# A change to a kernel

A Trainium2 kernel in raw Bass. Each change is traced through the code before it is run; then its result is given, and at the end why.

## The inputs

From the reference program:

~~~python
kernel_name = 'mk_flamingo_gated_d1_seqx_r4_1efb4c'
~~~

The reference program's inputs, by name, type and shape:

~~~text
x: float32 [8, 256, 512]
ctx_512: float32 [8, 256, 128]
g_xattn: float32 [1]
g_ffn: float32 [1]
L0_xattn_q_norm_w: float32 [512]
L0_xattn_k_norm_w: float32 [128]
L0_xattn_w_out: float32 [512, 512]
L0_ffn_A: float32 [64, 16, 512]
L0_ffn_B: float32 [64, 512, 16]
L0_ffn_W: float32 [512, 512]
L0_ffn_bias: float32 [512]
~~~

## The kernel

This version passes the check below. Parts that the changes do not touch are left out, as marked.

~~~python
import numpy as np
import concourse.bass as bass
from concourse import mybir
from contextlib import ExitStack
F32 = mybir.dt.float32
F32R = mybir.dt.float32r
BF16 = mybir.dt.bfloat16
ALU = mybir.AluOpType
ACT = mybir.ActivationFunctionType
AX = mybir.AxisListType
P = 128
BATCHES, SEQ, DIM = 8, 256, 512
TILES = SEQ // P
HEADS, KV = 16, 4
HD = DIM // HEADS
GROUP = HEADS // KV
CTX = KV * HD
CHUNKS = DIM // P
ADAPTERS, RANK, TOPK = 64, 16, 4
PER_CHUNK = P // RANK
ROUTES = ADAPTERS // PER_CHUNK
EPS = 1e-5
SCALE = HD ** -0.5
NEG = -1e30
LOWEST = -3.0e38
SHIFT_ROW = 3 * HD
CONST_COLS = {}
# ... lines 28 to 32 left out
N_CONST = _at
N_KEPT = CONST_COLS["mask"][1]
BANKS = 6
def _unit_order():
    u = [("F", "yT", 0), ("F", "yT", 1)]
    for v in range(4):
        u += [("A", "scores", 4 * v + k) for k in range(4)] + [("F", "vecs", v)]
    u += [("A", "maxT", 0), ("F", "ssq", 0), ("F", "normT", 0)]
    u += [("A", "st", n) for n in range(4)]
    u += [("F", "maskT", 0)] + [("F", "spread", v) for v in range(4)]
    u += [("A", "st", n) for n in range(4, 12)]
    u += [("A", "pv", 0), ("A", "pv", 1), ("N", "qkT", 0), ("N", "qkT", 1), ("N", "qkT", 2), ("F", "vsum", 0)]
    u += [("A", "pv", 2), ("A", "pv", 3), ("A", "proj", 0), ("A", "proj", 1)]
    return u
UNITS = _unit_order()
PLACE = {(kind, n): at for at, (_, kind, n) in enumerate(UNITS)}
def bank_of(kind, n):
    return PLACE[(kind, n)] % BANKS
def held_before(kind, n, here, before):
    at = PLACE[(kind, n)]
    for k in range(at - 1, -1, -1):
        if k % BANKS == at % BANKS and UNITS[k][0] in here:
            return (*UNITS[k], 0)
    for k in range(len(UNITS) - 1, -1, -1):
        if k % BANKS == at % BANKS and UNITS[k][0] in before:
            return (*UNITS[k], 1)
    return None
def build(nc, a):
    ctx = ExitStack()
    with ctx:
        def sb(name, shape, dt=F32):
            return ctx.enter_context(nc.sbuf_tensor(name, [P, *shape], dt))
        def sem(name):
            return ctx.enter_context(nc.semaphore(name))
        arena = (nc.sbuf_base + 31) // 32 * 32
        probs0 = sb("probs0", [KV, GROUP * P])
        probs1 = sb("probs1", [KV, 2, GROUP * P])
# ... lines 70 to 78 left out
        w_hi = {k: sb(f"w_{k}_hi", s, F32R) for k, s in w_shape.items()}
        w_lo = {k: sb(f"w_{k}_lo", s, F32R) for k, s in w_shape.items()}
# ... lines 81 to 109 left out
        r_rms = sb("r_rms", [TILES])
        inverse = sb("inverse", [DIM // HD])
        q_stack = sb("q_stack", [HEADS, SEQ], F32R)
        k_stack = sb("k_stack", [KV, SEQ], F32R)
        maxima = sb("maxima", [TILES * HEADS])
        minus_max = sb("minus_max", [P])
        yT_hi = sb("yT_hi", [CHUNKS, SEQ], F32R)
        yT_lo = sb("yT_lo", [CHUNKS, SEQ], F32R)
        vecs = sb("vecs", [ROUTES, SEQ])
        q_hi, q_lo = vecs[:, 0:CHUNKS, :], vecs[:, CHUNKS:ROUTES, :]
        k_hi, k_lo = roped[:, 0, 0:SEQ], roped[:, 0, SEQ:2 * SEQ]
        spread = sb("spread", [ROUTES, SEQ], BF16)
        ssqT = sb("ssqT", [SEQ])
# ... lines 123 to 128 left out
        v_hi = sb("v_hi", [SEQ], F32R)
        v_lo = sb("v_lo", [SEQ], F32R)
        qw_b = vecs[:, 4:6, :].rearrange("p a b -> p (a b)")
        kw_b = vecs[:, 6, 0:CTX]
        trig = ssqT[:, 0:2 * TILES * HD]
        stage = [x_out[:, :, :].rearrange("p a b -> p (a b)"),
                 spread[:, :, :].rearrange("p a b -> p (a b)").bitcast(F32)]
        banks = [ctx.enter_context(nc.psum_tensor(f"bank{k}", [P, 512], F32)) for k in range(BANKS)]
        acc = [ctx.enter_context(nc.psum_tensor(f"acc{t}", [P, 512], F32)) for t in range(TILES)]
        def bank(kind, n):
            return banks[bank_of(kind, n)]
        PER = dict(
            x_loaded=16, ctx_loaded=16, values_loaded=16, res_loaded=16, stacked=16 * 6 * KV, shift_stacked=32,
            x_out_free=32,
            yT_done=2, scores_done=16, vecs_done=4, ssq_done=1, maxT_done=1, normT_done=1, st_done=12,
            maskT_done=1, spread_done=4, pv_done=4, vsum_done=1, qkT_done=3, proj_done=2, acc_done=2,
            yT_hi_ready=2, vecs_ready=4, squared=4, ssqT_ready=1, minus_ready=1, exp_done=12, chosenT_ready=1,
            spread_ready=4, o_hi_ready=2, v_hi_ready=1, qk_hi_ready=3,
            yT_lo_ready=2, maxed=32, norms_taken=1, routed=1, stat_step=10, q_step=8, k_step=5, q_roped=2, k_roped=1, picked=4,
            vsum_ready=1, sums_taken=2, norm_step=4, quotient_ready=2, o_lo_ready=2, v_lo_ready=1, u_hi_ready=2, qk_lo_ready=3,
            x1_ready=2, y_step=4, rms_ready=1, var_ready=2, y_ready=2, out_ready=2, route_step=5,
            biased=1, masked=8, rooted=1, y_rooted=2, u_lo_ready=2)
        ONCE = ("const_loaded", "trig_loaded", "expand_loaded", "vectors_loaded", "gates_loaded", "w0_loaded",
                "w1_loaded", "w_hi_done", "w_lo_done", "tables", "gated", "constants", "expand_ready", "fills", "exponents")
        S = {k: sem(k) for k in (*PER, *ONCE)}
        def wait(eng, name, batch, done=None):
            eng.wait_ge(S[name], PER[name] * batch + (PER[name] if done is None else done))
        def settled_wait(eng, name, batch, done=None):
            value = PER[name] * batch + (PER[name] if done is None else done)
            if not isinstance(batch, int):
                value = eng.compute_val(value)
                eng.wait_ge(S[name], 1)
            eng.wait_ge(S[name], value)
        READ = {"yT": lambda n: ("yT_lo_ready", n + 1), "scores": lambda n: ("maxed", 2 * n + 2),
                "vecs": lambda n: ("squared", n + 1), "ssq": lambda n: ("ssqT_ready", 1),
                "maxT": lambda n: ("minus_ready", 1), "normT": lambda n: ("norms_taken", 1),
                "st": lambda n: ("exp_done", n + 1), "maskT": lambda n: ("chosenT_ready", 1),
                "spread": lambda n: ("spread_ready", n + 1),
                "pv": lambda n: (("sums_taken", "quotient_ready")[n % 2], n // 2 + 1),
                "vsum": lambda n: ("v_lo_ready", 1), "qkT": lambda n: ("qk_lo_ready", n + 1),
                "proj": lambda n: ("x1_ready", n + 1)}
        AHEAD = {"A": 0, "F": -1, "N": 1}
        def tile_of(u):
            return (u, 0, 0) if u < KV else ((u - KV) // 2, 1 - (u - KV) % 2, 1)
        def chain(eng, name, batch):
            count = [0]
            def did(ins, last=False):
                count[0] += 1
                assert count[0] <= PER[name]
                ins.then_inc(S[name], 1)
            def settle():
                wait(eng, name, batch, count[0])
            return did, settle
        def halves(ap, s):
            return ap.rearrange("p (g n s d) -> p g n s d", g=KV, s=2, d=HD // 2)[:, :, :, s, :]
        def run(eng, step):
            step(-1, "N", "")
            step(0, "AN", "N")
            with eng.Fori(1, BATCHES - 1) as i:
                step(i, "FAN", "AN")
            step(BATCHES - 1, "FA", "FAN")
            step(BATCHES, "F", "FA")
        block = ctx.enter_context(nc.Block())
        @block.sync
        def _(sp):
            def load_values(b):
                sp.dma_start(values[:, :, :], a["ctx"][b].rearrange("(t p) c -> p t c", p=P)
                             ).then_inc(S["values_loaded"], 16)
            def load_res(b):
                sp.dma_start(x_res[:, :, :], a["x"][b].rearrange("(t p) c -> p t c", p=P)
                             ).then_inc(S["res_loaded"], 16)
            def step(i, here, before):
                if here == "N":
                    sp.dma_start(trig, a["const"][:, CONST_COLS["cos"][0]:CONST_COLS["sin"][1]]
                                 ).then_inc(S["trig_loaded"], 16)
                    sp.dma_start(qw_b, a["qw"].broadcast_to([P, DIM])).then_inc(S["vectors_loaded"], 16)
                    sp.dma_start(kw_b, a["kw"].broadcast_to([P, CTX])).then_inc(S["vectors_loaded"], 16)
                    sp.dma_start(const[:, :], a["const"][:, 0:N_KEPT]).then_inc(S["const_loaded"], 16)
                    sp.dma_start(gates[:, 0:1], a["g_x"].broadcast_to([P, 1])).then_inc(S["gates_loaded"], 16)
                    sp.dma_start(gates[:, 1:2], a["g_f"].broadcast_to([P, 1])).then_inc(S["gates_loaded"], 16)
                    sp.dma_start(gated_bias[:, :], a["bias"].broadcast_to([P, DIM])).then_inc(S["gates_loaded"], 16)
                    sp.dma_start(expand_f, a["const"][:, slice(*CONST_COLS["expand"])]
                                 ).then_inc(S["expand_loaded"], 16)
                if "A" in here:
                    if "A" in before:
                        wait(sp, "pv_done", i - 1)
                    load_values(i)
                    if "F" in here:
                        wait(sp, "biased", i - 1)
                        wait(sp, "y_ready", i - 1)
                    load_res(i)
                    wait(sp, "minus_ready", i)
                    for t in range(TILES):
                        sp.dma_start(q_stack[SHIFT_ROW:SHIFT_ROW + 1, :, t * P:(t + 1) * P].bitcast(F32),
                                     minus_max[t * HEADS:(t + 1) * HEADS, :]).then_inc(S["shift_stacked"], 16)
                if "N" in here:
                    wait(sp, "qk_lo_ready", i + 1)
                    for g in range(KV):
                        rows = slice(g * HD, (g + 1) * HD)
                        for part, (qs, ks) in enumerate(((q_hi, k_hi), (q_lo, k_hi), (q_hi, k_lo))):
                            to = slice(part * HD, (part + 1) * HD)
                            sp.dma_start(q_stack[to, g * GROUP:(g + 1) * GROUP, :].bitcast(F32), qs[rows]
                                         ).then_inc(S["stacked"], 16)
                            sp.dma_start(k_stack[to, g, :].bitcast(F32), ks[rows]).then_inc(S["stacked"], 16)
                if "F" in here:
                    for t in range(TILES):
                        wait(sp, "out_ready", i - 1, t + 1)
                        sp.dma_start(a["out"][i - 1][t * P:(t + 1) * P, :], x_out[:, t, :]
                                     ).then_inc(S["x_out_free"], 16)
            run(sp, step)
            wait(sp, "x_out_free", BATCHES)
        @block.tensor
        def _(pe):
            def step(i, here, before):
                def take(kind, n, implied=None):
                    held = held_before(kind, n, here, before)
                    if held:
                        stage_, k, m, ago = held
                        name, count = READ[k](m)
                        if name != implied:
                            wait(pe, name, i + AHEAD[stage_] - ago, count)
                    return bank(kind, n)
                def products(out, terms, name, first=True, last=True):
                    for k, (l, r) in enumerate(terms):
                        ins = nc.tensor.matmul(out, l, r, start=(first and k == 0),
                                               stop=(last and k == len(terms) - 1), skip_group_check=True)
                    if name:
                        ins.then_inc(S[name], 1)
                f, n = i - 1, i + 1
                def y_transposed(t):
                    wait(pe, "y_ready", f, t + 1)
                    ps = take("yT", t)
                    for c in range(CHUNKS):
                        ins = nc.tensor.transpose(ps[:, c * P:(c + 1) * P], scratch[:, t, c * P:(c + 1) * P], ident)
                    ins.then_inc(S["yT_done"], 1)
                def scores(u):
                    ps = take("scores", u)
                    t = u // (HEADS // 2)
                    for k in range(2):
                        h = 2 * (u % (HEADS // 2)) + k
                        ins = nc.tensor.matmul(ps[:, k * SEQ:(k + 1) * SEQ],
                                               q_stack[0:SHIFT_ROW, h, t * P:(t + 1) * P],
                                               k_stack[0:SHIFT_ROW, h // GROUP, :], start=True, stop=True)
                    ins.then_inc(S["scores_done"], 1)
                def adapter_vecs(v):
                    if v == 0:
                        pe.wait_ge(S["w_lo_done"], 6)
                        wait(pe, "yT_lo_ready", f)
                    ps = take("vecs", v, "yT_lo_ready")
                    for k in range(2):
                        cols = slice((2 * v + k) * P, (2 * v + k + 1) * P)
                        terms = [(w[:, c, cols], y[:, c, :]) for w, y in
                                 ((w_hi["a"], yT_hi), (w_lo["a"], yT_hi), (w_hi["a"], yT_lo)) for c in range(CHUNKS)]
                        products(ps[:, k * SEQ:(k + 1) * SEQ], terms, "vecs_done" if k else None)
                def squared_norms():
                    wait(pe, "squared", f)
                    ps = take("ssq", 0)
                    for parity in range(2):
                        for q in range(4):
                            ins = nc.tensor.matmul(ps[q * HD:(q + 1) * HD, 0:SEQ],
                                                   pick[:, parity * HD:(parity + 1) * HD],
                                                   squares[:, 2 * q + parity, :], start=(parity == 0),
                                                   stop=(parity == 1), skip_group_check=True)
                    ins.then_inc(S["ssq_done"], 1)
                def norms_transposed():
                    wait(pe, "ssqT_ready", f)
                    ps = take("normT", 0)
                    for t in range(TILES):
                        ins = nc.tensor.transpose(ps[:, t * P:(t + 1) * P], ssqT[:, t * P:(t + 1) * P], ident)
                    ins.then_inc(S["normT_done"], 1)
                def maxima_transposed():
                    wait(pe, "maxed", i)
                    ps = take("maxT", 0)
                    nc.tensor.transpose(ps[0:TILES * HEADS, 0:P], maxima[:, :], ident).then_inc(S["maxT_done"], 1)
                def base(t, start, end):
                    if t == 0 and start == 0:
                        pe.wait_ge(S["w_lo_done"], 8)
                    toks = slice(t * P, (t + 1) * P)
                    terms = [(y[:, c, toks], w[:, c, :]) for y, w in
                             ((yT_hi, w_hi["w"]), (yT_lo, w_hi["w"]), (yT_hi, w_lo["w"])) for c in range(CHUNKS)]
                    products(acc[t][:, :], terms[start:end], None, first=(start == 0), last=False)
                def scores_T(u):
                    if u == 0:
                        wait(pe, "shift_stacked", i)
                    ps = take("st", u)
                    g, kb, t = tile_of(u)
                    nc.tensor.matmul(ps[:, :], k_stack[0:SHIFT_ROW + 1, g, kb * P:(kb + 1) * P],
                                     q_stack[0:SHIFT_ROW + 1, g * GROUP:(g + 1) * GROUP, t * P:(t + 1) * P],
                                     start=True, stop=True).then_inc(S["st_done"], 1)
                def mask_transposed():
                    wait(pe, "routed", f)
                    ps = take("maskT", 0)[:, :].bitcast(BF16)
                    for t in range(TILES):
                        ins = nc.tensor.transpose(ps[:, t * P:(t + 1) * P], chosen[:, t, :], ident_bf[:, :])
                    ins.then_inc(S["maskT_done"], 1)
                def mask_spread(v):
                    if v == 0:
                        wait(pe, "chosenT_ready", f)
                        pe.wait_ge(S["w_lo_done"], 11)
                    ps = take("spread", v)
                    for k in range(2):
                        ins = nc.tensor.matmul(ps[:, k * SEQ:(k + 1) * SEQ], expand[:, 2 * v + k, :], chosenT[:, :],
                                               start=True, stop=True)
                    ins.then_inc(S["spread_done"], 1)
                def attend(u):
                    t, with_values = u // 2, u % 2
                    if u == 0:
                        wait(pe, "values_loaded", i)
                    if not with_values:
                        wait(pe, "masked", i, 4 * (t + 1))
                        wait(pe, "exp_done", i, (4, 12)[t])
                    ps = take("pv", u)
                    for kb in range(t + 1):
                        for g in range(KV):
                            pr = probs1[:, g, kb, :] if t else probs0[:, g, :]
                            l = values[:, kb, g * HD:(g + 1) * HD] if with_values else ones[:, :]
                            ins = nc.tensor.matmul(ps[g * HD:(g + 1) * HD, :], l, pr, start=(kb == 0),
                                                   stop=(kb == t), skip_group_check=True)
                    ins.then_inc(S["pv_done"], 1)
                def chosen_sum():
                    wait(pe, "vsum_ready", f)
                    ps = take("vsum", 0)
                    nc.tensor.matmul(ps[:, 0:SEQ], spread_sum, ssqT[:, :], start=True, stop=True
                                     ).then_inc(S["vsum_done"], 1)
                def qk_transposed(u):
                    if u < TILES:
                        wait(pe, "q_roped", n, u + 1)
                    else:
                        wait(pe, "k_roped", n)
                    ps = take("qkT", u)
                    for c in range(CHUNKS if u < TILES else TILES):
                        src = roped[:, u, c * P:(c + 1) * P] if u < TILES else k_rope[:, c, :]
                        ins = nc.tensor.transpose(ps[:, c * P:(c + 1) * P], src, ident)
                    ins.then_inc(S["qkT_done"], 1)
                def project(t):
                    pe.wait_ge(S["w_lo_done"], 2)
                    wait(pe, "o_hi_ready", i, t + 1)
                    ps = take("proj", t)
                    terms = [(o[:, t, c * P:(c + 1) * P], w[:, c, :]) for o, w in
                             ((o_hi, w_hi["o"]), (o_hi, w_lo["o"]), (o_lo, w_hi["o"])) for c in range(CHUNKS)]
                    products(ps[:, :], terms[:2 * CHUNKS], None, last=False)
                    wait(pe, "o_lo_ready", i, t + 1)
                    products(ps[:, :], terms[2 * CHUNKS:], "proj_done", first=False)
                def delta(t):
                    if t == 0:
                        pe.wait_ge(S["w_lo_done"], 11)
                        pe.wait_ge(S["x_out_free"], 32)
                    toks = slice(t * P, (t + 1) * P)
                    for k in range(2):
                        if t == 0:
                            wait(pe, "u_hi_ready", f, k + 1)
                        products(acc[t][:, :], [(u_hi[:, j, toks], w[:, j, :]) for w in (w_hi["b"], w_lo["b"])
                                                for j in range(4 * k, 4 * k + 4)], None, first=False, last=False)
                    if t == 0:
                        wait(pe, "u_lo_ready", f)
                    products(acc[t][:, :], [(u_lo[:, j, toks], w_hi["b"][:, j, :]) for j in range(ROUTES)],
                             "acc_done", first=False)
                if here == "N":
                    pe.wait_ge(S["const_loaded"], 16)
                    pe.wait_ge(S["constants"], 1)
                    pe.wait_ge(S["fills"], 5)
                F, A, N = "F" in here, "A" in here, "N" in here
                if F:
                    y_transposed(0)
                    y_transposed(1)
                if A:
                    wait(pe, "stacked", i)
                for v in range(4):
                    if A:
                        for k in range(4):
                            scores(4 * v + k)
                    if F:
                        adapter_vecs(v)
# ... lines 402 to 408 left out
                    base(1, 0, 4)
                    norms_transposed()
                if A:
                    for u in range(4):
                        scores_T(u)
                if F:
                    base(1, 4, 12)
                if F:
                    if not A:
                        pe.wait_ge(S["expand_ready"], 1)
                    mask_transposed()
                    for v in range(4):
                        mask_spread(v)
                if A:
                    for u in range(4, 12):
                        scores_T(u)
                    attend(0)
# ... lines 426 to 428 left out
                        qk_transposed(u)
                if F:
                    chosen_sum()
                if A:
                    attend(2)
                    attend(3)
                if A:
                    project(0)
                    project(1)
                if F:
                    delta(0)
                    delta(1)
            run(pe, step)
        @block.scalar
        def _(act):
            def load_x(n):
                nc.scalar.dma_start(x_next[:, :, :], a["x"][n].rearrange("(t p) c -> p t c", p=P)
                                    ).then_inc(S["x_loaded"], 16)
                nc.scalar.dma_start(ctx_next[:, :, :], a["ctx"][n].rearrange("(t p) c -> p t c", p=P)
                                    ).then_inc(S["ctx_loaded"], 16)
            def load_weights(c):
                if c >= 2:
                    act.wait_ge(S["w_lo_done"], c - 1)
                nc.scalar.dma_start(stage[c % 2], a["weights"][c]).then_inc(S[f"w{c % 2}_loaded"], 16)
            def split_hi(c):
                act.wait_ge(S[f"w{c % 2}_loaded"], 16 * (c // 2 + 1))
                nc.scalar.copy(w_part(w_hi, c), stage[c % 2]).then_inc(S["w_hi_done"], 1)
            def step(i, here, before):
                f, n = i - 1, i + 1
                def exponentials(u):
                    g, kb, t = tile_of(u)
                    to = probs1[:, g, kb, :] if t else probs0[:, g, :]
                    wait(act, "st_done", i, u + 1)
                    nc.scalar.activation(to, bank("st", u)[:, :], ACT.Exp).then_inc(S["exp_done"], 1)
                def quotient_hi(t):
                    wait(act, "quotient_ready", i, t + 1)
                    nc.scalar.copy(o_hi[:, t, :], scratch[:, 1, :]).then_inc(S["o_hi_ready"], 1)
                if here == "N":
                    load_x(0)
                    load_weights(0)
                    load_weights(1)
                    act.wait_ge(S["gates_loaded"], 48)
                    nc.scalar.activation(gates[:, :], gates[:, :], ACT.Tanh).then_inc(S["gated"], 1)
                    split_hi(0)
                    split_hi(1)
                elif "N" in here:
                    wait(act, "k_roped", i)
                    load_x(n)
                if here == "AN":
                    act.wait_ge(S["expand_loaded"], 16)
                    nc.scalar.copy(expand[:, :, :].rearrange("p j c -> p (j c)"), expand_f
                                   ).then_inc(S["expand_ready"], 1)
                    for c in range(2, 12):
                        load_weights(c)
                        if c > 2:
                            split_hi(c - 1)
                    split_hi(11)
                if "F" in here:
                    for t in range(TILES):
                        wait(act, "yT_done", f, t + 1)
                        nc.scalar.copy(yT_hi[:, :, t * P:(t + 1) * P],
                                       bank("yT", t)[:, :].rearrange("p (c q) -> p c q", c=CHUNKS)
                                       ).then_inc(S["yT_hi_ready"], 1)
                    for v in range(4):
                        ps = bank("vecs", v)[:, :].rearrange("p (k t) -> p k t", k=2)
                        wait(act, "vecs_done", f, v + 1)
                        nc.scalar.copy(vecs[:, 2 * v:2 * v + 2, :], ps).then_inc(S["vecs_ready"], 1)
                        nc.scalar.activation(squares[:, 2 * v:2 * v + 2, :], ps, ACT.Square).then_inc(S["squared"], 1)
                    wait(act, "ssq_done", f)
                    nc.scalar.copy(ssqT[:, :], bank("ssq", 0)[:, 0:SEQ]).then_inc(S["ssqT_ready"], 1)
                if "A" in here:
                    wait(act, "maxT_done", i)
                    nc.scalar.mul(minus_max[0:TILES * HEADS, :].bitcast(F32R), bank("maxT", 0)[0:TILES * HEADS, 0:P],
                                  -1.0).then_inc(S["minus_ready"], 1)
                    for u in range(4):
                        exponentials(u)
                if "F" in here:
                    wait(act, "maskT_done", f)
                    nc.scalar.copy(chosenT[:, :], bank("maskT", 0)[:, :].bitcast(BF16)[:, 0:SEQ]
                                   ).then_inc(S["chosenT_ready"], 1)
                    for v in range(4):
                        wait(act, "spread_done", f, v + 1)
                        nc.scalar.copy(spread[:, 2 * v:2 * v + 2, :],
                                       bank("spread", v)[:, :].rearrange("p (k t) -> p k t", k=2)
                                       ).then_inc(S["spread_ready"], 1)
                if "A" in here:
                    for u in range(4, 12):
                        exponentials(u)
                if "A" in here:
                    quotient_hi(0)
                if "F" in here:
                    wait(act, "vsum_done", f)
                    nc.scalar.copy(v_hi[:, :], bank("vsum", 0)[:, 0:SEQ]).then_inc(S["v_hi_ready"], 1)
                if "N" in here:
                    for t in range(TILES):
                        wait(act, "qkT_done", n, t + 1)
                        if t == 0 and "F" in here:
                            wait(act, "vsum_ready", f)
                        nc.scalar.copy(q_hi[:, :, t * P:(t + 1) * P].bitcast(F32R),
                                       bank("qkT", t)[:, :].rearrange("p (c q) -> p c q", c=CHUNKS)
                                       ).then_inc(S["qk_hi_ready"], 1)
                    wait(act, "qkT_done", n)
                    nc.scalar.copy(k_hi.bitcast(F32R), bank("qkT", 2)[:, 0:SEQ]).then_inc(S["qk_hi_ready"], 1)
                if "A" in here:
                    quotient_hi(1)
            run(act, step)
        @block.vector
        def _(dve):
            def tables():
                cos, sin = (trig[:, k * TILES * HD:(k + 1) * TILES * HD] for k in range(2))
                todo = []
# ... lines 540 to 548 left out
                for out, l, r in todo:
                    dve.tensor_tensor(out, l, r, ALU.mult).then_inc(S["tables"], 1)
                return len(todo)
            def statistics(n):
                did, settle = chain(dve, "stat_step", n)
                wait(dve, "x_loaded", n)
                for t in range(TILES):
                    did(dve.bn_stats(stats[:, t, :], x_next[:, t, :]))
# ... lines 557 to 600 left out
            def maxima_of(b, units):
                for u in units:
                    t, ps = u // (HEADS // 2), bank("scores", u)
                    settled_wait(dve, "scores_done", b, u + 1)
                    if u >= 4:
                        settled_wait(dve, "maxed", b, 2 * u - 6)
                    for k in range(2):
                        h, keys = 2 * (u % (HEADS // 2)) + k, (t + 1) * P
                        slot = probs0[:, u % 4, k * SEQ:k * SEQ + keys]
                        dve.tensor_tensor_reduce(slot, ps[:, k * SEQ:k * SEQ + keys],
                                                 mask[:, 2 * P - keys:2 * P], 1.0, LOWEST, ALU.add, ALU.max,
                                                 maxima[:, t * HEADS + h:t * HEADS + h + 1]).then_inc(S["maxed"], 1)
# ... lines 613 to 631 left out
            def choose(f):
                for v in range(4):
                    wait(dve, "spread_ready", f, v + 1)
                    if v == 0:
                        wait(dve, "vecs_ready", f)
                    part = vecs[:, 2 * v:2 * v + 2, :]
                    dve.tensor_tensor(part, part, spread[:, 2 * v:2 * v + 2, :], ALU.mult).then_inc(S["picked"], 1)
                wait(dve, "picked", f)
                dve.tensor_reduce(ssqT[:, :], vecs[:, :, :].rearrange("p j t -> p t j"), AX.X, ALU.add
                                  ).then_inc(S["vsum_ready"], 1)
# ... lines 642 to 657 left out
            def quotient_lo(b, t):
                wait(dve, "o_hi_ready", b, t + 1)
                dve.tensor_tensor(o_lo[:, t, :], scratch[:, 1, :], o_hi[:, t, :].bitcast(F32), ALU.subtract
                                  ).then_inc(S["o_lo_ready"], 1)
            def v_low(f):
                wait(dve, "v_hi_ready", f)
                dve.tensor_tensor(v_lo[:, :], bank("vsum", 0)[:, 0:SEQ], v_hi[:, :].bitcast(F32), ALU.subtract
                                  ).then_inc(S["v_lo_ready"], 1)
            def spread_v(f, b):
                if b is not None:
                    wait(dve, "pv_done", b)
                for k in range(2):
                    js = slice(4 * k, 4 * k + 4)
                    dve.tensor_tensor(u_hi[:, js, :], spread[:, js, :],
                                      v_hi[:, :].bitcast(F32).unsqueeze(1).broadcast_to([P, 4, SEQ]), ALU.mult
                                      ).then_inc(S["u_hi_ready"], 1)
            def residual(b):
                did, settle = chain(dve, "y_step", b)
                for t in range(TILES):
                    wait(dve, "proj_done", b, t + 1)
                    if t == 0:
                        wait(dve, "res_loaded", b)
                    dve.scalar_tensor_tensor(out=x_res[:, t, :], in0=bank("proj", t)[:, :], scalar=gates[:, 0:1],
                                             in1=x_res[:, t, :], op0=ALU.mult, op1=ALU.add
                                             ).then_inc(S["x1_ready"], 1)
                    wait(dve, "x1_ready", b, t + 1)
                    did(dve.bn_stats(r_stats[:, t, :], x_res[:, t, :]))
                    settled_wait(dve, "y_step", b, 2 * t + 1)
                    did(dve.bn_aggr(r_aggr[:, t, :], r_stats[:, t, :]))
                    settle()
                    dve.tensor_scalar(r_rms[:, t:t + 1], r_aggr[:, t, 1:2], EPS, None, ALU.add
                                      ).then_inc(S["var_ready"], 1)
                    wait(dve, "y_rooted", b, t + 1)
                    dve.tensor_scalar(scratch[:, t, :], x_res[:, t, :], r_aggr[:, t, 0:1], r_rms[:, t:t + 1],
                                      ALU.subtract, ALU.mult).then_inc(S["y_ready"], 1)
            def result(f):
                wait(dve, "biased", f)
                for t in range(TILES):
                    wait(dve, "acc_done", f, t + 1)
                    dve.scalar_tensor_tensor(out=x_out[:, t, :], in0=acc[t][:, :], scalar=gates[:, 1:2],
                                             in1=x_out[:, t, :], op0=ALU.mult, op1=ALU.add
                                             ).then_inc(S["out_ready"], 1)
            def step(i, here, before):
# ... lines 701 to 709 left out
                    dve.tensor_copy(ident_bf[:, :], ident).then_inc(S["constants"], 1)
# ... lines 711 to 741 left out
                if "N" in here:
                    for t in range(TILES):
                        cols = slice(t * P, (t + 1) * P)
                        wait(dve, "qk_hi_ready", n, t + 1)
                        dve.tensor_tensor(q_lo[:, :, cols].bitcast(F32R),
                                          bank("qkT", t)[:, :].rearrange("p (c q) -> p c q", c=CHUNKS),
                                          q_hi[:, :, cols], ALU.subtract).then_inc(S["qk_lo_ready"], 1)
                    wait(dve, "qk_hi_ready", n)
                    dve.tensor_tensor(k_lo.bitcast(F32R), bank("qkT", 2)[:, 0:SEQ], k_hi, ALU.subtract
# ... lines 751 to 754 left out
                if "F" in here:
                    spread_v(f, i if "A" in here else None)
                if here == "N":
                    dve.wait_ge(S["gated"], 1)
                    dve.tensor_scalar(gated_bias[:, :], gated_bias[:, :], gates[:, 1:2], None, ALU.mult
                                      ).then_inc(S["gated"], 1)
                if "A" in here:
                    residual(i)
                if "F" in here:
                    result(f)
            run(dve, step)
        @block.gpsimd
        def _(pool):
            def split_lo(c):
                pool.wait_ge(S["w_hi_done"], c + 1)
                ins = pool.tensor_tensor(w_part(w_lo, c), stage[c % 2], w_part(w_hi, c).bitcast(F32), ALU.subtract)
                if c == 10:
                    ins.then_inc(S["x_out_free"], 32)
                else:
                    ins.then_inc(S["w_lo_done"], 1)
            def step(i, here, before):
                f, n = i - 1, i + 1
                if here == "N":
                    pool.memset(minus_half[:, :], -0.5).then_inc(S["exponents"], 1)
                    pool.wait_ge(S["exponents"], 1)
                if "N" in here:
                    wait(pool, "rms_ready", n)
                    flat = rms[:, :, :].rearrange("p a t -> p (a t)")
                    pool.tensor_tensor(flat, flat, minus_half[:, :], ALU.pow).then_inc(S["rooted"], 1)
                if here == "N":
                    for c in range(12):
                        split_lo(c)
                if "F" in here:
                    wait(pool, "x1_ready", f)
                    wait(pool, "x_out_free", f)
                    pool.wait_ge(S["gated"], 2)
                    pool.tensor_tensor(x_out[:, :, :], x_res[:, :, :],
                                       gated_bias[:, :].unsqueeze(1).broadcast_to([P, TILES, DIM]), ALU.add
                                       ).then_inc(S["biased"], 1)
                if "A" in here:
                    for u in range(8):
                        t, g = u // KV, u % KV
                        block_ = (probs1[:, g, 1, :] if t else probs0[:, g, :]).rearrange("p (n q) -> p n q", n=GROUP)
                        settled_wait(pool, "exp_done", i, 5 + 2 * g if t else g + 1)
                        pool.affine_select(out=block_, in_=block_, compare_op=ALU.is_ge, fill=0.0, base=0,
                                           pattern=[[0, GROUP], [1, P]], channel_multiplier=-1
                                           ).then_inc(S["masked"], 1)
                if "F" in here:
                    wait(pool, "v_lo_ready", f)
                    if "A" in here:
                        wait(pool, "pv_done", i)
                    for k in range(2):
                        js = slice(4 * k, 4 * k + 4)
                        pool.tensor_tensor(u_lo[:, js, :], spread[:, js, :],
                                           v_lo[:, :].bitcast(F32).unsqueeze(1).broadcast_to([P, 4, SEQ]), ALU.mult
                                           ).then_inc(S["u_lo_ready"], 1)
                if "A" in here:
                    for t in range(TILES):
                        wait(pool, "var_ready", i, t + 1)
                        pool.tensor_tensor(r_rms[:, t:t + 1], r_rms[:, t:t + 1], minus_half[:, 0:1], ALU.pow
                                           ).then_inc(S["y_rooted"], 1)
            run(pool, step)
W_PIECES = [("o", 0), ("o", 1), ("a", 0), ("a", 1), ("a", 2), ("a", 3), ("w", 0), ("w", 1),
            ("b", 0), ("b", 1), ("b", 2), ("b", 3)]
PIECE = 1024
def w_part(w, c):
    name, k = W_PIECES[c]
    return w[name][:, :, :].rearrange("p a b -> p (a b)")[:, k * PIECE:(k + 1) * PIECE]
def constants():
    t = np.zeros((P, N_CONST), np.float32)
    def put(name, value):
        t[:, slice(*CONST_COLS[name])] = np.asarray(value, np.float32).reshape(P, -1)
# ... lines 827 to 844 left out
def kernel(**inputs):
    import concourse.bacc as bacc
    from concourse.bass_utils import run_bass_kernel_spmd
    w_out, A, B, W = (np.asarray(inputs[k]) for k in ("L0_xattn_w_out", "L0_ffn_A", "L0_ffn_B", "L0_ffn_W"))
# ... lines 849 to 862 left out
    for name, value in given.items():
        value = np.ascontiguousarray(value)
        arrays[f"in_{name}"] = value
        a[name] = nc.dram_tensor(f"in_{name}", value.shape, mybir.dt.from_np(value.dtype), kind="ExternalInput").ap()
    a["out"] = nc.dram_tensor("out_0", (BATCHES, SEQ, DIM), F32, kind="ExternalOutput").ap()
# ... lines 868 to 871 left out
~~~

## The check

Each version is built for the chip and then run in the instruction-level simulator with its race detector on. The run must end, and the outputs must be finite and agree with the reference within bounds. A version can fail by a data race, a semaphore race, a deadlock, NaN or inf, wrong values, a read of memory that it has not written, or a refusal by the build. The simulator fills memory that was never written with NaN and refuses most reads of bytes that still belong to an earlier tile.

## Change 1, to the kernel above

~~~diff
--- before.py
+++ after.py
@@ -113,6 +113,7 @@
         k_stack = sb("k_stack", [KV, SEQ], F32R)
         maxima = sb("maxima", [TILES * HEADS])
         minus_max = sb("minus_max", [P])
+        y_arena = (nc.sbuf_base + 31) // 32 * 32
         yT_hi = sb("yT_hi", [CHUNKS, SEQ], F32R)
         yT_lo = sb("yT_lo", [CHUNKS, SEQ], F32R)
         vecs = sb("vecs", [ROUTES, SEQ])
@@ -132,13 +133,16 @@
         kw_b = vecs[:, 6, 0:CTX]
         trig = ssqT[:, 0:2 * TILES * HD]
         stage = [x_out[:, :, :].rearrange("p a b -> p (a b)"),
-                 spread[:, :, :].rearrange("p a b -> p (a b)").bitcast(F32)]
+                 spread[:, :, :].rearrange("p a b -> p (a b)").bitcast(F32),
+                 *(nc.alloc_sbuf_tensor_at(f"in_yT_{k}", [P, PIECE], F32, offset=y_arena + 4 * PIECE * k)[:, :]
+                   for k in range(2)),
+                 *(probs1[:, g, :, :].rearrange("p k c -> p (k c)") for g in range(1, KV))]
         banks = [ctx.enter_context(nc.psum_tensor(f"bank{k}", [P, 512], F32)) for k in range(BANKS)]
         acc = [ctx.enter_context(nc.psum_tensor(f"acc{t}", [P, 512], F32)) for t in range(TILES)]
         def bank(kind, n):
             return banks[bank_of(kind, n)]
         PER = dict(
-            x_loaded=16, ctx_loaded=16, values_loaded=16, res_loaded=16, stacked=16 * 6 * KV, shift_stacked=32,
+            x_loaded=16, ctx_loaded=16, values_loaded=16, res_loaded=16, stacked0=96, stacked1=96, stacked2=96, stacked3=96, shift_stacked=32,
             x_out_free=32,
             yT_done=2, scores_done=16, vecs_done=4, ssq_done=1, maxT_done=1, normT_done=1, st_done=12,
             maskT_done=1, spread_done=4, pv_done=4, vsum_done=1, qkT_done=3, proj_done=2, acc_done=2,
@@ -148,8 +152,8 @@
             vsum_ready=1, sums_taken=2, norm_step=4, quotient_ready=2, o_lo_ready=2, v_lo_ready=1, u_hi_ready=2, qk_lo_ready=3,
             x1_ready=2, y_step=4, rms_ready=1, var_ready=2, y_ready=2, out_ready=2, route_step=5,
             biased=1, masked=8, rooted=1, y_rooted=2, u_lo_ready=2)
-        ONCE = ("const_loaded", "trig_loaded", "expand_loaded", "vectors_loaded", "gates_loaded", "w0_loaded",
-                "w1_loaded", "w_hi_done", "w_lo_done", "tables", "gated", "constants", "expand_ready", "fills", "exponents")
+        ONCE = ("const_loaded", "trig_loaded", "expand_loaded", "vectors_loaded", "gates_loaded", "w_hi_done",
+                "w_lo_by_pool", "w_lo_by_dve", *(f"w{s}_loaded" for s in range(len(stage))), "tables", "gated", "constants", "expand_ready", "fills", "exponents")
         S = {k: sem(k) for k in (*PER, *ONCE)}
         def wait(eng, name, batch, done=None):
             eng.wait_ge(S[name], PER[name] * batch + (PER[name] if done is None else done))
@@ -159,6 +163,25 @@
                 value = eng.compute_val(value)
                 eng.wait_ge(S[name], 1)
             eng.wait_ge(S[name], value)
+        def split_lo(eng, c):
+            s = c % len(stage)
+            eng.wait_ge(S["w_hi_done"], c + 1)
+            ins = eng.tensor_tensor(w_part(w_lo, c), stage[s], w_part(w_hi, c).bitcast(F32), ALU.subtract)
+            if c == X_OUT_LAST:
+                ins.then_inc(S["x_out_free"], 32)
+            else:
+                ins.then_inc(S["w_lo_by_pool" if c in LO_BY_POOL else "w_lo_by_dve"], 1)
+        def wait_split(eng, c):
+            if c == X_OUT_LAST:
+                eng.wait_ge(S["x_out_free"], 32)
+            elif c in LO_BY_POOL:
+                eng.wait_ge(S["w_lo_by_pool"], LO_BY_POOL.index(c) + 1)
+            else:
+                eng.wait_ge(S["w_lo_by_dve"], LO_BY_DVE.index(c) + 1)
+        def wait_all_split(eng):
+            eng.wait_ge(S["x_out_free"], 32)
+            eng.wait_ge(S["w_lo_by_pool"], len(LO_BY_POOL) - 1)
+            eng.wait_ge(S["w_lo_by_dve"], len(LO_BY_DVE))
         READ = {"yT": lambda n: ("yT_lo_ready", n + 1), "scores": lambda n: ("maxed", 2 * n + 2),
                 "vecs": lambda n: ("squared", n + 1), "ssq": lambda n: ("ssqT_ready", 1),
                 "maxT": lambda n: ("minus_ready", 1), "normT": lambda n: ("norms_taken", 1),
@@ -228,8 +251,8 @@
                         for part, (qs, ks) in enumerate(((q_hi, k_hi), (q_lo, k_hi), (q_hi, k_lo))):
                             to = slice(part * HD, (part + 1) * HD)
                             sp.dma_start(q_stack[to, g * GROUP:(g + 1) * GROUP, :].bitcast(F32), qs[rows]
-                                         ).then_inc(S["stacked"], 16)
-                            sp.dma_start(k_stack[to, g, :].bitcast(F32), ks[rows]).then_inc(S["stacked"], 16)
+                                         ).then_inc(S[f"stacked{g}"], 16)
+                            sp.dma_start(k_stack[to, g, :].bitcast(F32), ks[rows]).then_inc(S[f"stacked{g}"], 16)
                 if "F" in here:
                     for t in range(TILES):
                         wait(sp, "out_ready", i - 1, t + 1)
@@ -262,6 +285,8 @@
                         ins = nc.tensor.transpose(ps[:, c * P:(c + 1) * P], scratch[:, t, c * P:(c + 1) * P], ident)
                     ins.then_inc(S["yT_done"], 1)
                 def scores(u):
+                    if u in (0, 2, 4, 6):
+                        wait(pe, f"stacked{u // 2}", i)
                     ps = take("scores", u)
                     t = u // (HEADS // 2)
                     for k in range(2):
@@ -272,7 +297,6 @@
                     ins.then_inc(S["scores_done"], 1)
                 def adapter_vecs(v):
                     if v == 0:
-                        pe.wait_ge(S["w_lo_done"], 6)
                         wait(pe, "yT_lo_ready", f)
                     ps = take("vecs", v, "yT_lo_ready")
                     for k in range(2):
@@ -301,8 +325,6 @@
                     ps = take("maxT", 0)
                     nc.tensor.transpose(ps[0:TILES * HEADS, 0:P], maxima[:, :], ident).then_inc(S["maxT_done"], 1)
                 def base(t, start, end):
-                    if t == 0 and start == 0:
-                        pe.wait_ge(S["w_lo_done"], 8)
                     toks = slice(t * P, (t + 1) * P)
                     terms = [(y[:, c, toks], w[:, c, :]) for y, w in
                              ((yT_hi, w_hi["w"]), (yT_lo, w_hi["w"]), (yT_hi, w_lo["w"])) for c in range(CHUNKS)]
@@ -324,7 +346,6 @@
                 def mask_spread(v):
                     if v == 0:
                         wait(pe, "chosenT_ready", f)
-                        pe.wait_ge(S["w_lo_done"], 11)
                     ps = take("spread", v)
                     for k in range(2):
                         ins = nc.tensor.matmul(ps[:, k * SEQ:(k + 1) * SEQ], expand[:, 2 * v + k, :], chosenT[:, :],
@@ -361,7 +382,6 @@
                         ins = nc.tensor.transpose(ps[:, c * P:(c + 1) * P], src, ident)
                     ins.then_inc(S["qkT_done"], 1)
                 def project(t):
-                    pe.wait_ge(S["w_lo_done"], 2)
                     wait(pe, "o_hi_ready", i, t + 1)
                     ps = take("proj", t)
                     terms = [(o[:, t, c * P:(c + 1) * P], w[:, c, :]) for o, w in
@@ -370,9 +390,6 @@
                     wait(pe, "o_lo_ready", i, t + 1)
                     products(ps[:, :], terms[2 * CHUNKS:], "proj_done", first=False)
                 def delta(t):
-                    if t == 0:
-                        pe.wait_ge(S["w_lo_done"], 11)
-                        pe.wait_ge(S["x_out_free"], 32)
                     toks = slice(t * P, (t + 1) * P)
                     for k in range(2):
                         if t == 0:
@@ -391,8 +408,6 @@
                 if F:
                     y_transposed(0)
                     y_transposed(1)
-                if A:
-                    wait(pe, "stacked", i)
                 for v in range(4):
                     if A:
                         for k in range(4):
@@ -412,11 +427,8 @@
                     for u in range(4):
                         scores_T(u)
                 if F:
+                    mask_transposed()
                     base(1, 4, 12)
-                if F:
-                    if not A:
-                        pe.wait_ge(S["expand_ready"], 1)
-                    mask_transposed()
                     for v in range(4):
                         mask_spread(v)
                 if A:
@@ -432,6 +444,9 @@
                 if A:
                     attend(2)
                     attend(3)
+                if here == "AN":
+                    wait_all_split(pe)
+                    pe.wait_ge(S["expand_ready"], 1)
                 if A:
                     project(0)
                     project(1)
@@ -447,12 +462,13 @@
                 nc.scalar.dma_start(ctx_next[:, :, :], a["ctx"][n].rearrange("(t p) c -> p t c", p=P)
                                     ).then_inc(S["ctx_loaded"], 16)
             def load_weights(c):
-                if c >= 2:
-                    act.wait_ge(S["w_lo_done"], c - 1)
-                nc.scalar.dma_start(stage[c % 2], a["weights"][c]).then_inc(S[f"w{c % 2}_loaded"], 16)
+                s = c % len(stage)
+                if c >= len(stage):
+                    wait_split(act, c - len(stage))
+                nc.scalar.dma_start(stage[s], a["weights"][c]).then_inc(S[f"w{s}_loaded"], 16)
             def split_hi(c):
-                act.wait_ge(S[f"w{c % 2}_loaded"], 16 * (c // 2 + 1))
-                nc.scalar.copy(w_part(w_hi, c), stage[c % 2]).then_inc(S["w_hi_done"], 1)
+                act.wait_ge(S[f"w{c % len(stage)}_loaded"], 16 * (c // len(stage) + 1))
+                nc.scalar.copy(w_part(w_hi, c), stage[c % len(stage)]).then_inc(S["w_hi_done"], 1)
             def step(i, here, before):
                 f, n = i - 1, i + 1
                 def exponentials(u):
@@ -465,12 +481,12 @@
                     nc.scalar.copy(o_hi[:, t, :], scratch[:, 1, :]).then_inc(S["o_hi_ready"], 1)
                 if here == "N":
                     load_x(0)
-                    load_weights(0)
-                    load_weights(1)
+                    for c in range(len(stage)):
+                        load_weights(c)
                     act.wait_ge(S["gates_loaded"], 48)
                     nc.scalar.activation(gates[:, :], gates[:, :], ACT.Tanh).then_inc(S["gated"], 1)
-                    split_hi(0)
-                    split_hi(1)
+                    for c in range(4):
+                        split_hi(c)
                 elif "N" in here:
                     wait(act, "k_roped", i)
                     load_x(n)
@@ -478,11 +494,10 @@
                     act.wait_ge(S["expand_loaded"], 16)
                     nc.scalar.copy(expand[:, :, :].rearrange("p j c -> p (j c)"), expand_f
                                    ).then_inc(S["expand_ready"], 1)
-                    for c in range(2, 12):
-                        load_weights(c)
-                        if c > 2:
-                            split_hi(c - 1)
-                    split_hi(11)
+                    for c in range(4, len(W_PIECES)):
+                        if c + 3 < len(W_PIECES):
+                            load_weights(c + 3)
+                        split_hi(c)
                 if "F" in here:
                     for t in range(TILES):
                         wait(act, "yT_done", f, t + 1)
@@ -494,12 +509,14 @@
                         wait(act, "vecs_done", f, v + 1)
                         nc.scalar.copy(vecs[:, 2 * v:2 * v + 2, :], ps).then_inc(S["vecs_ready"], 1)
                         nc.scalar.activation(squares[:, 2 * v:2 * v + 2, :], ps, ACT.Square).then_inc(S["squared"], 1)
-                    wait(act, "ssq_done", f)
-                    nc.scalar.copy(ssqT[:, :], bank("ssq", 0)[:, 0:SEQ]).then_inc(S["ssqT_ready"], 1)
                 if "A" in here:
                     wait(act, "maxT_done", i)
                     nc.scalar.mul(minus_max[0:TILES * HEADS, :].bitcast(F32R), bank("maxT", 0)[0:TILES * HEADS, 0:P],
                                   -1.0).then_inc(S["minus_ready"], 1)
+                if "F" in here:
+                    wait(act, "ssq_done", f)
+                    nc.scalar.copy(ssqT[:, :], bank("ssq", 0)[:, 0:SEQ]).then_inc(S["ssqT_ready"], 1)
+                if "A" in here:
                     for u in range(4):
                         exponentials(u)
                 if "F" in here:
@@ -511,6 +528,8 @@
                         nc.scalar.copy(spread[:, 2 * v:2 * v + 2, :],
                                        bank("spread", v)[:, :].rearrange("p (k t) -> p k t", k=2)
                                        ).then_inc(S["spread_ready"], 1)
+                if here == "AN":
+                    wait_all_split(act)
                 if "A" in here:
                     for u in range(4, 12):
                         exponentials(u)
@@ -758,6 +777,8 @@
                     dve.wait_ge(S["gated"], 1)
                     dve.tensor_scalar(gated_bias[:, :], gated_bias[:, :], gates[:, 1:2], None, ALU.mult
                                       ).then_inc(S["gated"], 1)
+                    for c in LO_BY_DVE:
+                        split_lo(dve, c)
                 if "A" in here:
                     residual(i)
                 if "F" in here:
@@ -765,13 +786,6 @@
             run(dve, step)
         @block.gpsimd
         def _(pool):
-            def split_lo(c):
-                pool.wait_ge(S["w_hi_done"], c + 1)
-                ins = pool.tensor_tensor(w_part(w_lo, c), stage[c % 2], w_part(w_hi, c).bitcast(F32), ALU.subtract)
-                if c == 10:
-                    ins.then_inc(S["x_out_free"], 32)
-                else:
-                    ins.then_inc(S["w_lo_done"], 1)
             def step(i, here, before):
                 f, n = i - 1, i + 1
                 if here == "N":
@@ -782,8 +796,8 @@
                     flat = rms[:, :, :].rearrange("p a t -> p (a t)")
                     pool.tensor_tensor(flat, flat, minus_half[:, :], ALU.pow).then_inc(S["rooted"], 1)
                 if here == "N":
-                    for c in range(12):
-                        split_lo(c)
+                    for c in LO_BY_POOL:
+                        split_lo(pool, c)
                 if "F" in here:
                     wait(pool, "x1_ready", f)
                     wait(pool, "x_out_free", f)
@@ -817,6 +831,7 @@
 W_PIECES = [("o", 0), ("o", 1), ("a", 0), ("a", 1), ("a", 2), ("a", 3), ("w", 0), ("w", 1),
             ("b", 0), ("b", 1), ("b", 2), ("b", 3)]
 PIECE = 1024
+LO_BY_POOL, LO_BY_DVE, X_OUT_LAST = (0, 1, 2, 3, 4, 7), (5, 6, 8, 9, 10, 11), 7
 def w_part(w, c):
     name, k = W_PIECES[c]
     return w[name][:, :, :].rearrange("p a b -> p (a b)")[:, k * PIECE:(k + 1) * PIECE]
~~~

### Trace

1. The diff, hunk by hunk.
 - `y_arena` records the SBUF address of `yT_hi`.
 - `stage` grows from 2 to 7 slots: `x_out`, `spread`, two aliases over `yT_hi`/`yT_lo`, and `probs1[:, 1..3]`.
 - `stacked` (384 per batch) becomes `stacked0..3` (96 each).
 - `w_lo_done` is split into `w_lo_by_pool` and `w_lo_by_dve`; there are 7 `w{s}_loaded` semaphores.
 - `split_lo`, `wait_split` and `wait_all_split` become shared helpers.
 - SP: the stacking DMAs increment the semaphore of their group.
 - PE: `scores` waits per group; the `stacked` wait ahead of the `v` loop goes; the weight waits go from `adapter_vecs`, `base`, `mask_spread`, `project` and `delta`; `mask_transposed` moves before `base(1, 4, 12)`; step "AN" gains `wait_all_split(pe)` and the `expand_ready` wait.
 - ACT: 7 early loads, 4 early splits, a new pipeline in "AN", the `ssqT` copy after `minus_max`, and `wait_all_split(act)`.
 - DVE and Pool share the low splits; `LO_BY_POOL`, `LO_BY_DVE` and `X_OUT_LAST` are added.

2. Slots and sizes. Piece c uses slot c % 7: pieces 0 and 7 on `x_out`, 1 and 8 on `spread`, 2 and 9 on `yT_hi`, 3 and 10 on `yT_lo`, 4 and 11 on `probs1[1]`, 5 on `probs1[2]`, 6 on `probs1[3]`. `yT_hi` is 4*256 F32 = 4096 bytes and the alias step is `4 * PIECE` = 4096, so the two aliases land on the two tensors. `probs1[:, g]` is 2*512 = 1024 elements. The shapes match; the aliases take no new space.

3. Does the new load pipeline deadlock? ACT loads 0..6 without waiting and splits 0..3 high in "N". In "AN", trip c=4 loads piece 7 after `wait_split(act, 0)`, which needs `w_lo_by_pool` >= 1; Pool's split of piece 0 itself waits for `w_hi_done` >= 1. Trip c=5 loads 8 behind piece 1, c=7 loads 10 behind piece 3. Trip c=8 loads 11 behind piece 4, needing count 5; Pool does piece 4 after `w_hi_done` >= 5, given by trip c=4. Trips 9..11 load nothing. No load needs a DVE split, so DVE standing in `split_lo(dve, 11)` until ACT has split piece 11 closes no cycle.

4. Do the counts agree? Pool does 0,1,2,3,4,7; piece 7 raises `x_out_free` by 32, so five remain, matching `len(LO_BY_POOL) - 1`. DVE does six, matching `len(LO_BY_DVE)`. `w_hi_done` rises on ACT in piece order. These counts hold.

5. Are the borrowed buffers free again before real use? `probs1` is first written by `exponentials(4)` in step 0, after `wait_all_split(act)` in ACT program order, and that wait covers the readers on Pool and DVE. `yT_hi` and `spread` are first written in F of step 1, later on ACT. `yT_lo` is written behind `yT_hi`, by DVE. `x_out` is written by Pool behind `x_out_free`. What else sits at `arena` over `probs1` (lines 70 to 78) is left out; no verdict is taken from it.

6. Removed weight waits: the first users of `w_*["a"]`, `["w"]`, `["b"]` and `expand` are in F of step 1, on PE after `wait_all_split(pe)` and `expand_ready` in "AN". `project(0)` of step 0 also stands behind that wait. `w_hi` is covered because each low split follows its high split. This closes.

7. Moved units. `mask_transposed` still takes `maskT` after `scores_T(0..3)` and before the spreads, so the order of bank takes stays that of `UNITS`. `base` uses only `acc`. ACT now waits `maxT_done` before `ssq_done`; the PE lines around both are partly left out, and the printed bank order has `maxT` before `ssq`. Nothing printed shows a cycle.

8. Does each `scores` have its group? Units u and u+8 read heads 2(u%8) and 2(u%8)+1, group (u%8)//2. `if u in (0, 2, 4, 6)` waits `stacked{u // 2}`, and u = 8..15 come later. Each group has 3 parts times 2 DMAs times 16 = 96. The reads of `q_stack` and `k_stack` are covered.

9. What else did the removed `wait(pe, "stacked", i)` order? The sources of the `q_stack` DMAs among them are `q_hi, q_lo = vecs[:, 0:CHUNKS, :], vecs[:, CHUNKS:ROUTES, :]`. In step i ("FAN"), ACT overwrites that memory for batch f with `nc.scalar.copy(vecs[:, 2 * v:2 * v + 2, :], ps)`, behind `wait(act, "vecs_done", f, v + 1)` only. Formerly `vecs_done` came from PE after all 384 stacking increments, so every DMA read of `vecs` preceded the overwrite.

10. By hand at i = 1, v = 0. PE runs `scores(0..3)`, waiting `stacked0` >= 192 and `stacked1` >= 192 (96*1 + 96). Then `adapter_vecs(0)` waits `yT_lo_ready`, takes its bank and raises `vecs_done`. `stacked2` and `stacked3` are first waited on at `scores(4)` and `scores(6)`, after that. ACT may now write `vecs[:, 0:2, :]` on all 128 partitions. The group 2 DMA reads `q_hi[64:96]`, chunks 0..3, and group 3 reads `q_hi[96:128]`; chunks 0 and 1 are the bytes being written.

11. Does another line order them? ACT's earlier waits in this step are `k_roped` and `yT_done`; neither follows the group 2 or 3 DMAs. PE's `y_ready`, `maxed` and `yT_lo_ready` come from compute engines, and no printed wait on those paths consumes `stacked2` or `stacked3`. SP issues group 2 after group 1 on one queue, but the Trainium skill's DMA page states that completion is not FIFO per issuing engine and that ordering comes from the completion semaphore. So `stacked1` reaching its count says nothing of group 2. The suspicion stands.

12. At v = 1 the copy to `vecs[:, 2:4]` follows `scores(4..7)` and both remaining waits, so it is ordered; likewise v = 2, 3 over `q_lo`. The hole is v = 0 alone, in every step with both F and A, i = 1..7. Step 0 has no F, and step 8 has no A.

13. Weighing: the weight pipeline, counts and borrowed slots close on their waits. The unordered pair is ACT's copy into `vecs[:, 0:2, :]` against the group 2 and 3 stacking DMA reads, present on every schedule as a missing order even where timing leaves the values right. The forecast is a data race in SBUF, first at i = 1.

Verdict before the run: it fails with a data race (chance of passing: 6 in 100).

### Result

The version failed with a data race.

~~~text
RaceCondition: Single-core race (core 0)
WRITE(vecs) without proper synchronization with prior op READ(vecs) that updates stacked2 to 176, but this WRITE only waited on stacked2 >= 96. The prior op is SDMA packets on HWDGE queue of SP (qSPDynamicHW) engines 0,1,2,3,4,5,6,7,8,9,10,11,12,13,14,15 (#52 on engine 0).
Prior Instruction I-113 :  SP DMACopy out=[dt.float32@q_stack_set+264192:[[4096, 32], [1, 1024]]] in=[dt.float32@vecs_set+131072:[[2048, 32], [1, 1024]]] queue=qSPDynamicHW mode=Copy oob_is_err=True cce_op=AluOpType.bypass single_packet=False ant_dge_precooked=False  update:S[stacked2]+=16
Current Instruction I-1620 : ACT TensorCopy wait:S[vecs_done]>=R[Activation_tmp_1617] out=[dt.float32@vecs_set:[[2048, 128], [1, 512]]] in=[dt.float32@bank0_set:[[512, 128], [1, 512]]]  update:S[vecs_ready]++1
~~~

## Trying a fix

Steps 9 to 11 found this: the prior READ raises `stacked2` to 176, towards 192 for batch 1, while the ACT WRITE of `vecs` holds only 96, batch 0's count. `vecs_done` must follow `stacked2` and `stacked3`; the wait belongs in `adapter_vecs(0)`, leaving early scores free.

~~~diff
--- before.py
+++ after.py
@@ -298,4 +298,7 @@
                 def adapter_vecs(v):
                     if v == 0:
+                        if "A" in here:
+                            wait(pe, "stacked2", i)
+                            wait(pe, "stacked3", i)
                         wait(pe, "yT_lo_ready", f)
                     ps = take("vecs", v, "yT_lo_ready")
~~~

PE now holds all four group counts for batch i before `vecs_done` rises, so ACT's first copy follows every stacking read. Those DMAs are issued in step i - 1 and need nothing from `adapter_vecs(0)`, so no cycle arises. Step 8 stacks nothing and skips the waits. The remaining risk is a writer of `roped` in the left-out DVE lines that follows only an early `scores_done`, or an untried later hazard of the weight pipeline. Chance of passing: 85 in 100.

The patched version passed the check.

The run confirms that the missing order was the fault and that nothing else in the check fails; the patched version was not run on a chip. The patch cures it, with slightly more order than needed: the matmuls of `adapter_vecs(0)` do not read `vecs`, yet now stand behind all four groups, which gives up that overlap. ACT could wait for `stacked2` and `stacked3` instead, ahead of its copy at v = 0. `scores(0..3)` keep their per-group waits.

## Why change 1 failed

The deciding rule is on the Trainium skill's DMA page: a DMA's full semaphore count, not a part of it, shows that it is done, so a compute engine may overwrite its source only once it is ordered behind the DMA's completion. Before the change, `wait(pe, "stacked", i)` ahead of the `v` loop put the full count into every `vecs_done`. On a chip the missing order could let overwritten q values be stacked; not run.

The trace in hindsight. The forecast was right, by the real cause. Steps 9 to 11 decided it. Step 11 reaches a true conclusion by loose reasons. It leans on completion not being FIFO, although group 2 is issued after group 1, so `stacked1` would not cover it under FIFO either. It also names `maxed`, but at i = 1 the bank takes before `adapter_vecs(0)` wait on `sums_taken`, `quotient_ready`, `x1_ready`, `qk_lo_ready` and `exp_done`, none of which follows the group 2 or 3 DMAs.

The message confirms group 2. Group 3 follows from the same lines but is not named, and the patch waits for both, so the run does not tell them apart.

Step 5 left the `arena` lines open and named DVE as writer of `yT_lo` from lines not printed; step 7 rested on partly left-out PE lines. The patched version's pass supports these in the simulator only, as it does for the writers of `roped`, which the forecast of the try left open.

To carry over. When one wait on DMAs is split into later per-group waits, check what the old wait also ordered through other semaphores, above all the overwriting of the DMAs' source buffer by another engine.
